# A change to a kernel

A Trainium2 kernel in raw Bass. Each change is traced through the code before it is run; then its result is given, and at the end why.

## The inputs

From the reference program:

~~~python
kernel_name = 'mk_gnn_resnorm_d4_gnn_r16_982e66'
~~~

The reference program's inputs, by name, type and shape:

~~~text
x: float32 [3125, 128]
src: int32 [103125]
dst: int32 [103125]
edge_type_3: int32 [103125]
L0_gnn_W: float32 [3, 128, 128]
L0_gnn_a_src: float32 [3, 128]
L0_gnn_a_dst: float32 [3, 128]
L0_gnn_b: float32 [3, 128]
L1_gnn_g_in: float32 [128]
L1_gnn_be_in: float32 [128]
L1_gnn_w1: float32 [128, 256]
L1_gnn_b1: float32 [256]
L1_gnn_g1: float32 [256]
L1_gnn_be1: float32 [256]
L1_gnn_w2: float32 [256, 128]
L1_gnn_b2: float32 [128]
L1_gnn_g2: float32 [128]
L1_gnn_be2: float32 [128]
L2_gnn_W: float32 [3, 128, 128]
L2_gnn_att_src: float32 [3, 4, 32]
L2_gnn_att_dst: float32 [3, 4, 32]
L2_gnn_bias: float32 [3, 128]
L2_gnn_rel_w: float32 [3]
L3_gnn_wq: float32 [128, 128]
L3_gnn_bq: float32 [128]
L3_gnn_wk: float32 [128, 128]
L3_gnn_bk: float32 [128]
L3_gnn_wv: float32 [128, 128]
L3_gnn_bv: float32 [128]
L3_gnn_wo: float32 [128, 128]
L3_gnn_bo: float32 [128]
L3_gnn_w1: float32 [128, 512]
L3_gnn_b1: float32 [512]
L3_gnn_w2: float32 [512, 128]
L3_gnn_b2: float32 [128]
L3_gnn_g1: float32 [128]
L3_gnn_be1: float32 [128]
L3_gnn_g2: float32 [128]
L3_gnn_be2: float32 [128]
~~~

## The kernel

This version passes the check below. Parts that the changes do not touch are left out, as marked.

~~~python
from contextlib import ExitStack
import concourse.bass as bass
from concourse import mybir
F32 = mybir.dt.float32
F16 = mybir.dt.float16
BF16 = mybir.dt.bfloat16
I32 = mybir.dt.int32
U32 = mybir.dt.uint32
ALU = mybir.AluOpType
ACT = mybir.ActivationFunctionType
AX = mybir.AxisListType
N = 3125
P = 125
NB = N // P
D = 128
PAD = 128
ROWS = 128
# ... lines 18 to 47 left out
def prepare(nc, K, S):
# ... lines 49 to 51 left out
    with ExitStack() as ctx:
        sb = lambda name, shape, dt: ctx.enter_context(nc.sbuf_tensor(name, shape, dt))
# ... lines 54 to 59 left out
        above = shared_room[:].bitcast(F16)[:, 0:NCH // SUB * NG].rearrange("p (c g) -> p c g", c=NCH // SUB)
        ones = sb("ones16", [P, P], F16)
# ... lines 62 to 69 left out
        seen = sb("seen", [P, DG, WIN * CH], F16)
# ... lines 71 to 73 left out
        order = sb("order", [P, NG], F16)
        ki = sb("ki", [P, GE], I32)
        pi = sb("pi", [P, PAD, 2], I32)
# ... lines 77 to 85 left out
        with nc.Block() as block:
# ... lines 87 to 112 left out
            def _(pool):
# ... lines 114 to 124 left out
                pool.iota(pi[:], [[1, PAD], [0, 2]], channel_multiplier=0).then_inc(iotas, 1)
# ... lines 126 to 134 left out
            def _(v):
# ... lines 136 to 167 left out
                for n, (c0, c1) in enumerate(((0, CUT), (CUT, P))):
                    v.tensor_tensor(picked[:, c0:c1], K.ps[0:P, 5 + n, 0:(c1 - c0) * DG].rearrange("p (c j) -> p c j", j=DG),
                                    K.ident[0:P, c0:c1].unsqueeze(2).to_broadcast([P, c1 - c0, DG]),
# ... lines 171 to 202 left out
                ins = v.tensor_tensor(cols, cols, gb[:].unsqueeze(2).to_broadcast([P, DG, WIN * CH]), ALU.subtract)
                ins.then_inc(based, 1)
                v.wait_ge(based, 1)
                link(v.tensor_scalar(seen[:], cols, float(GW), None, ALU.is_lt, ALU.add, accum_out=found[:, 0:1]))
                link(v.tensor_scalar(seen[:], cols, 0.0, None, ALU.is_lt, ALU.add, accum_out=found[:, 1:2]))
# ... lines 208 to 214 left out
                v.tensor_scalar(K.wide[0:1, :], found[0:1, 3:4], float(E), None, ALU.is_lt)
            @block.scalar
            def _(act):
                act.wait_ge(made, 1)
                for tile in (K.stage[:].rearrange("p a r h d -> p (a r h d)"), K.total[:].rearrange("p a h d -> p (a h d)")):
                    tile = tile.rearrange("p (n w) -> p n w", w=320)
                    act.activation(tile, K.zeros[:, 0:320].unsqueeze(1).to_broadcast([ROWS, tile.shape[1], 320]), ACT.Copy)
# ... lines 222 to 250 left out
def count_edges(nc, K, S):
# ... lines 252 to 256 left out
    with ExitStack() as ctx:
        sb = lambda name, shape, dt: ctx.enter_context(nc.sbuf_tensor(name, shape, dt))
        lo1 = sb("lo1", [P, P // DG, PAD, WIN], BF16)
        col1 = sb("col1", [P, SLOTS, GE], BF16)
        stage, total = K.stage, K.total
        lo_wide = lo1[:].rearrange("p s l w -> p (s l w)")[:, 0:SLOTS * PAD].rearrange("p (s l) -> p s l", l=PAD)
# ... lines 263 to 265 left out
        with nc.Block() as block:
            @block.gpsimd
            def _(pool):
                with pool.Fori(0, NB) as i:
                    pool.wait_ge(moved, 5 * i + 7)
                    for own in [stage[0:P, bass.ds(i % STAGES, 1), r, bass.ds(i, 1), 0:P] for r in range(R)] + \
                            [total[0:P, bass.ds(i % 2, 1), bass.ds(i, 1), 0:P]]:
                        own = own.rearrange("p a h d -> p (a h) d")
                        pool.tensor_tensor(own, own, K.ident16[0:P, 0:P].unsqueeze(1), ALU.add).then_inc(diag, 1)
            @block.vector
            def _(v):
                wide = v.value_load(K.wide[0:1, 0:1], min_val=0, max_val=1)
                with v.If(wide < 1):
                    with v.Fori(0, NB) as i:
                        for b in range(P // DG):
                            v.wait_ge(counted, i * (P // DG) + b + 1)
                            if b % OHS == 0:
                                v.tensor_tensor(
                                    lo1[:, b:b + OHS], K.iota_pair[:].unsqueeze(1).to_broadcast([P, OHS, PAD, WIN]),
                                    K.window_lo[:, bass.ds(i * (P // DG) + b, OHS)].unsqueeze(2)
                                    .to_broadcast([P, OHS, PAD, WIN]), ALU.is_equal)
                            for w in range(WIN):
                                ins = v.tensor_scalar(
                                    col1[:, b % OHS * WIN + w], K.iota_col[:],
                                    K.window_col[:, bass.ds(i * (P // DG) + b, 1), w], None, ALU.is_equal)
                            ins.then_inc(hot, 1)
                with v.Else():
                    with v.Fori(0, NG // OHS) as i:
                        for s in range(OHS):
                            with v.Fori(0, STEPS) as c:
                                v.wait_ge(wide_used, i * (OHS * STEPS) + s * STEPS + c + 1)
                                base = K.group_base[:, bass.ds(i * OHS + s, 1)]
                                for w in range(SLOTS):
                                    v.tensor_scalar(lo_wide[:, w], K.iota_col[:, 0:PAD],
                                                    K.keys[:, bass.ds(c * SLOTS + w, 1), 0], None, ALU.is_equal)
                                    ins = v.tensor_scalar(col1[:, w], K.iota_col[:], base,
                                                          K.keys[:, bass.ds(c * SLOTS + w, 1), 1],
# ... lines 303 to 305 left out
            def _(pe):
                pe.sem_inc(counted, OHS)
                pe.sem_inc(moved, 1)
                def add_up(i, n, own=True):
# ... lines 310 to 312 left out
                    for half, (h0, h1) in enumerate(HALVES):
                        for r in range(R):
                            ins = pe.matmul(K.ps[0:P, OHS + half, 0:(h1 - h0) * NB], K.ident16[0:P, 0:P],
                                            stage[0:P, bass.ds(slot, 1), r, h0:h1, bass.ds(25 * q, 25)]
# ... lines 317 to 353 left out
            def _(act):
                act.sem_inc(taken, OHS)
                def move_total(i, n):
# ... lines 357 to 360 left out
                    for half, (h0, h1) in enumerate(HALVES):
                        ins = act.activation(total[0:P, bass.ds(slot, 1), h0:h1, 25 * q:25 * q + 25]
# ... lines 363 to 366 left out
                with act.Fori(0, NB) as i:
                    act.wait_ge(stored, 64 * i + 64)
                    for b in range(P // DG):
                        act.wait_ge(counted, i * (P // DG) + b + 1 + OHS)
                        dst = stage[0:P, bass.ds(i % STAGES, 1), :, :, DG * b:DG * (b + 1)]
# ... lines 372 to 378 left out
            def _(sp):
                sp.sem_inc(stored, 64 * STAGES)
                with sp.Fori(0, NB) as i:
                    sp.wait_ge(diag, 4 * i + 4)
                    sp.wait_ge(stored, 64 * i + 64 * STAGES)
                    for r in range(R):
                        sp.dma_start(K.counts[r, :, bass.ds(i, 1)].rearrange("p a h d -> p (a h d)"),
                                     stage[:, bass.ds(i % STAGES, 1), r].rearrange("p a h d -> p (a h d)")).then_inc(stored, 16)
                    sp.dma_start(K.counts_all[:, bass.ds(i, 1)].rearrange("p a h d -> p (a h d)"),
                                 total[:, bass.ds(i % 2, 1)].rearrange("p a h d -> p (a h d)")).then_inc(stored, 16)
# ... lines 389 to 414 left out
def batch_norm(nc, K, S, tag, z, out, g=None, b=None, relu=False, rows=None, bias=None):
    with ExitStack() as ctx:
        sb = lambda name, shape, dt: ctx.enter_context(nc.sbuf_tensor(tag + name, shape, dt))
# ... lines 418 to 422 left out
        with nc.Block() as block:
# ... lines 424 to 434 left out
            def _(v):
                link = Chain(v, own)
                for m in range(7):
                    if rows is not None and m % 2 == 0:
                        dst, got = bank(v, m)
                        v.tensor_scalar(dst, got, 1.0 if bias is None else bias, None,
                                        ALU.mult if bias is None else ALU.add).then_inc(filled_v, 1)
# ... lines 442 to 460 left out
            def _(act):
                if rows is not None:
                    for m in range(1, 7, 2):
                        dst, got = bank(act, m)
                        act.activation(dst, got, ACT.Identity, bias=0.0 if bias is None else bias).then_inc(filled_a, 1)
# ... lines 466 to 468 left out
                act.activation(out[:, 1700:N], z[:, 1700:N], ACT.Relu if relu else ACT.Identity,
                               bias=sc[:, 1:2], scale=sc[:, 0:1])
@phase
def rows_norm(nc, K, S, tag, x, cols=None, dst=None, store=None):
    PIECES = ((0, 12), (12, 20), (20, NB))
    by_act = lambda k: k < 16 or k == 24
    with ExitStack() as ctx:
        sb = lambda name, shape, dt: ctx.enter_context(nc.sbuf_tensor(tag + name, shape, dt))
# ... lines 477 to 484 left out
        with nc.Block() as block:
# ... lines 486 to 503 left out
            def _(v):
# ... lines 505 to 516 left out
                def scale(p):
# ... lines 518 to 527 left out
                for p in range(3):
                    if p < 2:
                        statistics(p + 1)
                    scale(p)
# ... lines 532 to 537 left out
            def _(act):
                for p, (k0, k1) in enumerate(PIECES):
# ... lines 540 to 542 left out
                    for k in range(k0, k1):
                        if by_act(k):
                            act.activation(x[:, k], read(k), ACT.Identity, bias=shift[:, k:k + 1],
                                           scale=mv[:, k, 1:2]).then_inc(by_a, 1)
# ... lines 547 to 561 left out
class Scores:
    def __init__(self, sb, S, H, F, hx, rooms):
# ... lines 564 to 573 left out
        self.mv = sb("mv", [P, NB, (4 if H == 1 else 6) * H * F], F16)
        self.top = sb("top", [P, 1], F32)
        self.thr = sb("thr", [P, 2, NB, H], F32)
# ... lines 577 to 588 left out
    def move_and_exp(self, act, K):
# ... lines 590 to 594 left out
        act.activation(self.u[:, 1], self.asg[:], ACT.Exp, scale=0.2).then_inc(self.ur, 1)
# ... lines 596 to 603 left out
    def factors(self, v, link):
        H, F, FH, hx, u, val, thr, gmax = self.H, self.F, D // self.H, self.hx, self.u, self.val, self.thr, self.gmax
# ... lines 606 to 609 left out
        link(ins)
        a_s = hx[:, :, D:D + H]
        v.tensor_reduce(gmax[:, 0, 0:H], a_s.rearrange("p b h -> p h b"), AX.X, ALU.max).then_inc(self.mx, 1)
        v.tensor_reduce(gmax[:, 0, H:H + 1], self.piece[:], AX.X, ALU.max).then_inc(self.mx, 1)
        link(v.tensor_scalar(thr[:, 0], a_s, -1.0, None, ALU.mult))
        link(v.tensor_scalar(thr[:, 1], a_s, -STEEP, None, ALU.mult))
        v.wait_ge(self.mxr, 1)
        G = gmax[:, 1, 0:H].unsqueeze(1).to_broadcast([P, NB, H])
        v.tensor_tensor(self.asg[:], a_s, G, ALU.subtract).then_inc(self.asr, 1)
        link(v.tensor_scalar(self.top[:], gmax[:, 1, H:H + 1], TINY, None, ALU.max))
        link(v.reciprocal(self.sv[:, 0:1], self.top[:]))
        link(v.tensor_scalar(self.sv[:, 1:2], self.sv[:, 0:1], TOP, None, ALU.mult))
        if F > FH + 1:
            link(v.memset(val[:, :, :, :, 0, F - 1:F], 1.0))
            link(v.memset(val[:, :, :, :, 1, F - 1:F], self.sign))
        v.wait_ge(self.ur, 2)
        link(v.tensor_scalar(u[:, 2:4], u[:, 0:2], self.sv[:, 1:2], None, ALU.mult))
    def addends(self, v, link):
        H = self.H
        G = self.gmax[:, 1, 0:H].unsqueeze(1).to_broadcast([P, NB, H])
        link(v.tensor_tensor(self.t[:], self.hx[:, :, D + H:D + 2 * H], G, ALU.add))
        v.tensor_scalar(self.tm[:, :, :, 1], self.t[:], 0.8, 0.0, ALU.mult, ALU.min).then_inc(self.tr, 1)
        v.tensor_scalar(self.tm[:, :, :, 0], self.t[:], -0.8, 0.0, ALU.mult, ALU.min).then_inc(self.tr, 1)
    def values(self, v, q):
        H, FH, s = self.H, D // self.H, slice(5 * q, 5 * q + 5)
        h4 = self.hx[:, s, 0:D].rearrange("p b (h f) -> p b h f", h=H)
        ub = lambda i: self.u[:, i, s].unsqueeze(3).to_broadcast([P, 5, H, FH])
        val = self.val[:, q % self.rooms]
        v.tensor_scalar(val[:, :, :, 0, FH:FH + 1], self.u[:, 1, s].unsqueeze(3), TOP, None, ALU.mult
                        ).then_inc(self.vals_ready, 1)
        v.tensor_scalar(val[:, :, :, 1, FH:FH + 1], self.u[:, 0, s].unsqueeze(3), self.sign * TOP, None, ALU.mult
                        ).then_inc(self.vals_ready, 1)
        v.tensor_tensor(val[:, :, :, 0, 0:FH], h4, ub(3), ALU.mult).then_inc(self.vals_ready, 1)
        v.scalar_tensor_tensor(val[:, :, :, 1, 0:FH], h4, self.sign, ub(2), ALU.mult,
                               ALU.mult).then_inc(self.vals_ready, 1)
    def low(self, v, q):
        s = slice(5 * q, 5 * q + 5)
        v.wait_ge(self.part, q + 1)
        v.tensor_tensor(self.parts[:, s, :, 1], self.val[:, q % self.rooms].rearrange("p b h a f -> p b h (a f)"),
                        self.parts[:, s, :, 0], ALU.subtract).then_inc(self.ready, 1)
@phase
def layer_one(nc, K, S, tag, k, counts, z, degree=False):
    F, AHEAD = D + 2, 3
    VALUES_AFTER, LOW_AFTER = {1: 2, 5: 3, 10: 4}, {3: 1, 8: 2, 13: 3, 18: 4}
    HIGH_AFTER = {1: 1, 4: 2, 9: 3, 14: 4}
    with ExitStack() as ctx:
# ... lines 656 to 662 stand in the diff
        msk = sb("msk", [P, 5, 5, PAD], F16)
        sel = sb("sel", [P, 5, 2, 5, PAD], F16)
        tmp = sb("tmp", [P, 5, F], F32)
        landed = [S(f"{tag}_landed{c}") for c in range(5)]
        (padded, mready, turns, below, masked, used, full, half, drained, root) = (S(tag + "_" + n) for n in (
            "padded", "mready", "turns", "below", "masked", "used", "full", "half", "drained", "root"))
        def sums_complete(eng, g, b):
            if b < 4:
                eng.wait_ge(full, 4 * g + b + 1)
            else:
                eng.wait_ge(used, 25 * g + 50)
# ... lines 674 to 680 stand in the diff
            def _(sp):
                for c in range(5):
                    sp.dma_start(ct[:, c], counts[:, 0:5, 5 * c:5 * c + 5]).then_inc(landed[c], 16)
                with sp.Fori(1, 5) as g:
                    first = sp.snap(5 * g)
                    ready_first(sp, first)
                    for c in range(5):
                        sp.wait_ge(used, 25 * g + 5 * c + 5)
                        sp.dma_start(ct[:, c], counts[:, bass.ds(first, 5), 5 * c:5 * c + 5]).then_inc(landed[c], 16)
            @block.scalar
            def _(act):
# ... lines 692 to 699 stand in the diff
                    act.sem_inc(turns, 1)
                    act.activation(tmp[:, b], K.ps[0:P, b, 0:F], ACT.Copy,
                                   scale=Q.c[:, bass.ds(5 * g + b, 1), 0, 0]).then_inc(half, 1)
                Q.move_and_exp(act, K)
                for m in range(7):
                    n = min(4, NB - 4 * m)
                    act.wait_ge(Q.adp, m + 1)
                    act.activation(ad[:, 4 * m:4 * m + n, 0:P], K.ps[0:P, m, 0:n * P].rearrange("p (b c) -> p b c", c=P),
# ... lines 708 to 714 stand in the diff
                    step(0, s)
                    if s in HIGH_AFTER:
                        Q.high(act, HIGH_AFTER[s])
                for s in range(AHEAD):
                    step(1, s)
                for b in range(5):
                    drain(0, b)
                with act.Fori(1, 4) as g:
                    for s in range(AHEAD, NB):
                        step(g, s)
                    for s in range(AHEAD):
                        step(g + 1, s)
                    for b in range(5):
                        drain(g, b)
                for s in range(AHEAD, NB):
                    step(4, s)
                for b in range(5):
                    drain(4, b)
                if degree:
                    act.wait_ge(root, 1)
                    act.activation(K.dinv[:], K.dinv[:], ACT.Sqrt).then_inc(root, 1)
            @block.vector
            def _(v):
                link = Chain(v, Q.own)
                v.sem_inc(drained, 5)
                v.sem_inc(below, 5)
                def products(g, s):
# ... lines 742 to 748 stand in the diff
                    v.tensor_tensor(sel[:, s % 5, 1], ct[0:P, s // 5, :, s % 5], sel[:, s % 5, 0], ALU.subtract
                                    ).then_inc(masked, 1)
                def step(g, s):
                    products(g, s)
                    rest(*((g, s - 1) if s else (g - 1, NB - 1)))
                def drain(g, b):
                    sums_complete(v, g, b)
                    v.wait_ge(half, 5 * g + b + 1)
                    if degree:
                        v.tensor_copy(K.dinv[:, bass.ds(5 * g + b, 1)], K.ps[0:P, b, F - 1:F])
                        v.tensor_copy(K.dinv2[:, bass.ds(5 * g + b, 1)], K.ps[0:P, b, 2 * F - 1:2 * F])
                    v.scalar_tensor_tensor(num[:, bass.ds(5 * g + b, 1)].rearrange("p a f -> p (a f)"),
                                           K.ps[0:P, b, F:2 * F], Q.c[:, bass.ds(5 * g + b, 1), 0, 1], tmp[:, b],
                                           ALU.mult, ALU.add).then_inc(drained, 1)
                Q.factors(v, link)
                Q.values(v, 0)
# ... lines 765 to 770 stand in the diff
                    if s in VALUES_AFTER:
                        Q.values(v, VALUES_AFTER[s])
                    if s in LOW_AFTER:
                        Q.low(v, LOW_AFTER[s])
                for s in range(AHEAD):
                    step(1, s)
                v.wait_ge(Q.ur, 3)
                for b in range(5):
                    drain(0, b)
                with v.Fori(1, 4) as g:
                    for s in range(AHEAD, NB):
                        step(g, s)
                    for s in range(AHEAD):
                        step(g + 1, s)
                    for b in range(5):
                        drain(g, b)
                for s in range(AHEAD, NB):
                    step(4, s)
                rest(4, NB - 1)
                for b in range(5):
                    drain(4, b)
                v.wait_ge(drained, 30)
                if degree:
                    link(v.tensor_tensor(K.dinv[:], K.dinv[:], K.dinv2[:], ALU.add))
                    v.tensor_scalar(K.dinv[:], K.dinv[:], 1.0, None, ALU.max).then_inc(root, 1)
                link(v.reciprocal(rden[:], num[:, :, D]))
                link(v.tensor_scalar(rden[:], rden[:], Q.top[:], None, ALU.mult))
                v.tensor_tensor(z[0:P], num[:, :, 0:D], rden[:].unsqueeze(2).to_broadcast([P, NB, D]), ALU.mult)
                if degree:
                    v.wait_ge(root, 2)
                    v.reciprocal(K.dinv[:], K.dinv[:])
            @block.tensor
            def _(pe):
                Q.project(pe, K, k)
                for m in range(7):
                    w = min(500, N - 500 * m)
                    pe.wait_ge(Q.projv, (NB - 1 - m) // 7 * 7 + m + 1)
                    pe.matmul(K.ps[0:P, m, 0:w], K.wext[:, k, D + 1:D + 2].to_broadcast([D, P]),
                              K.zT[:, 500 * m:500 * m + w], start=True, stop=True).then_inc(Q.adp, 1)
                pe.sem_inc(used, 25)
                def turn(g, first):
                    for s in range(NB):
                        if s % 5 == 0:
                            pe.wait_ge(landed[s // 5], 16 * g + 16)
                            if first:
                                pe.wait_ge(Q.ready, s // 5 + 1)
                        pe.wait_ge(masked, 25 * g + s + 1)
                        for b in range(5):
                            if s == 0:
                                if first:
                                    pe.wait_ge(Q.adt, b + 1)
                                pe.wait_ge(drained, 5 * g + b + 1)
                                pe.matmul(K.ps[:, b, 0:2 * F], K.zeros[0:P, 0:128], K.zeros[0:P, 0:2 * F], start=True,
                                          stop=True)
                            for a in range(2):
                                for p in range(2):
                                    ins = pe.matmul(K.ps[:, b, a * F:(a + 1) * F], sel[:, s % 5, a, b],
                                                    Q.mv[:, s, (2 * p + a) * F:(2 * p + a + 1) * F],
                                                    start=False, stop=False, skip_group_check=True)
                            if s == NB - 1 and b < 4:
                                ins.then_inc(full, 1)
                        ins.then_inc(used, 1)
                turn(0, True)
                with pe.Fori(1, 5) as g:
                    turn(g, False)
@phase
def layer_heads(nc, K, S, tag, k, counts, r):
    H, F, AHEAD = 4, 33, 3
    HF = H * F
    VALUES_AFTER, LOW_AFTER = {3: 2, 8: 3, 13: 4}, {2: 1, 6: 2, 11: 3, 16: 4}
    HIGH_AFTER = {4: 2, 9: 3, 14: 4}
    by_act = lambda s: list(range(2 if s % 8 == 7 else 1, H))
    masks = [sum(len(by_act(i)) for i in range(s)) for s in range(NB + 1)]
    with ExitStack() as ctx:
        sb = lambda name, shape, dt: ctx.enter_context(nc.sbuf_tensor(tag + name, shape, dt))
        hx = sb("hx", [P, NB, D + 8], F32)
        num = hx[:].rearrange("p b f -> p (b f)")[:, 0:NB * HF].rearrange("p (b h f) -> p b h f", b=NB, h=H)
        Q = Scores(sb, lambda n: S(tag + "_" + n), H, F, hx, 2)
        ct = sb("ct", [ROWS, 5, 5, 5, PAD], F16)
        ad = sb("ad", [P, 2, H, 5 * PAD], F32)
        sel = sb("sel", [P, 5, H, 5, PAD], F16)
        spread = K.ps[0:P].rearrange("p (h k) f -> p h (k f)", h=H)[:, :, 0:5 * PAD].rearrange("p h (b d) -> p h b d", d=PAD)
        ROUNDS = [(5 + 4 * m, 5 + m % 3) for m in range(5)]
        adr = ad[0:H, 1].rearrange("p h d -> p (h d)")[:, 0:20 * PAD].rearrange("p (b d) -> p b d", d=PAD)
        msk = sb("msk", [P, 5, 3, 5, PAD], F16)
        tmp = sb("tmp", [P, 2, 2 * HF], F32)
        rden = sb("rden", [P, NB, 4], F32)
        landed = [S(f"{tag}_landed{c}") for c in range(5)]
        (padded, adst, ad_landed, masked, used, full, scaled, drained, mready, turns) = (
            S(tag + "_" + n) for n in ("padded", "adst", "ad_landed", "masked", "used", "full", "scaled", "drained",
                                       "mready", "turns"))
        with nc.Block() as block:
# ... lines 863 to 869 stand in the diff
            def _(sp):
                for c in range(5):
                    sp.dma_start(ct[:, c], counts[:, 0:5, 5 * c:5 * c + 5]).then_inc(landed[c], 16)
                sp.wait_ge(padded, 1)
                sp.wait_ge(Q.adt, 9)
                sp.dma_start(K.ad_rows[0:H, 5:NB], adr).then_inc(adst, 16)
                sp.wait_ge(adst, 16)
                with sp.Fori(1, 5) as g:
                    slot, first = sp.snap(g % 2), sp.snap(5 * g)
                    made, had = sp.snap(25 * g + 1), sp.snap(16 * g)
                    ready_first(sp, slot, first, made, had)
                    sp.wait_ge(used, made)
                    sp.wait_ge(ad_landed, had)
                    sp.dma_start(ad[:, bass.ds(slot, 1)].rearrange("p a h d -> p (a h) d"),
                                 K.ad_rows[0:H, bass.ds(first, 5)].rearrange("h b d -> h (b d)").partition_broadcast(P)
                                 ).then_inc(ad_landed, 16)
                    for c in range(5):
                        sp.wait_ge(used, 25 * g + 5 * c + 5)
                        sp.dma_start(ct[:, c], counts[:, bass.ds(first, 5), 5 * c:5 * c + 5]).then_inc(landed[c], 16)
            @block.scalar
            def _(act):
                act.sem_inc(ad_landed, 16)
                def step(g, s):
# ... lines 893 to 901 stand in the diff
                    act.wait_ge(Q.adp, h + 1)
                    act.activation(ad[:, 0, h].rearrange("p (b d) -> p b d", d=PAD)[:, :, 0:P], spread[:, h, :, 0:P],
                                   ACT.Copy).then_inc(Q.adt, 1)
# ... lines 905 to 911 stand in the diff
                    if s in HIGH_AFTER:
                        Q.high(act, HIGH_AFTER[s])
                    if s < 5:
                        b0, bank = ROUNDS[s]
                        act.wait_ge(Q.adp, 5 + s)
                        act.activation(adr[:, b0 - 5:b0 - 1, 0:P], K.ps[0:H, bank, 0:500].rearrange("p (b c) -> p b c", c=P),
                                       ACT.Copy).then_inc(Q.adt, 1)
                with act.Fori(1, 5) as g:
                    act.wait_ge(ad_landed, 16 * g + 16)
                    for s in range(NB):
                        step(g, s)
            @block.vector
            def _(v):
                link = Chain(v, Q.own)
                v.sem_inc(drained, 5)
                v.sem_inc(masked, 5)
                wr = K.relw[0:P, 3 + r:4 + r]
                def step(g, s):
                    n, c = len(by_act(s)), ct[0:P, s // 5, :, s % 5]
                    v.wait_ge(ad_landed, 16 * g + 16)
                    v.wait_ge(landed[s // 5], 16 * g + 16)
# ... lines 933 to 943 stand in the diff
                    for p in range(2):
                        if p == 1:
                            v.wait_ge(Q.ready, 3 * q + 1)
                        v.tensor_scalar(Q.mv[:, s, (4 + p) * HF:(5 + p) * HF].rearrange("p b (h f) -> p b h f", h=H),
                                        Q.parts[:, s, :, p].rearrange("p b h (a f) -> p b h a f", a=2)[:, :, :, 1],
                                        -1.0, None, ALU.mult).then_inc(Q.ready, 1)
                def drain(g):
                    for b in range(6):
                        if b < 4:
                            v.wait_ge(full, 4 * g + b + 1)
                        elif b == 4:
                            v.wait_ge(used, 25 * g + 50)
                        if b < 5:
                            v.tensor_tensor(tmp[:, b % 2].rearrange("p (x f) -> p x f", f=F),
                                            K.ps[0:P, b, 0:2 * HF].rearrange("p (x f) -> p x f", f=F),
                                            Q.c[:, bass.ds(5 * g + b, 1)].rearrange("p b h a -> p (b h a)").unsqueeze(2)
                                            .to_broadcast([P, 2 * H, F]), ALU.mult).then_inc(drained, 1)
                        if b > 0:
                            v.wait_ge(drained, 5 * g + b + 5)
                            t4 = tmp[:, (b - 1) % 2].rearrange("p (h a f) -> p h a f", h=H, a=2)
                            v.tensor_tensor(num[:, bass.ds(5 * g + b - 1, 1)].rearrange("p b h f -> p (b h) f"),
                                            t4[:, :, 0], t4[:, :, 1], ALU.add).then_inc(scaled, 1)
                            v.wait_ge(scaled, 5 * g + b)
                if r == 0:
                    bias = K.rows[0:P, 0:D]
                    link(v.tensor_scalar(bias, bias, wr, None, ALU.mult))
                    for i in range(1, R):
                        link(v.scalar_tensor_tensor(bias, K.rows[0:P, i * D:(i + 1) * D], K.relw[0:P, 3 + i:4 + i], bias,
                                                    ALU.mult, ALU.add))
                    link(v.tensor_tensor(K.x[:], K.x[:], bias.unsqueeze(1).to_broadcast([P, NB, D]), ALU.add))
                Q.factors(v, link)
                Q.values(v, 0)
# ... lines 976 to 982 stand in the diff
                    if s in VALUES_AFTER:
                        Q.values(v, VALUES_AFTER[s])
                    if s in LOW_AFTER:
                        low(LOW_AFTER[s])
                for s in range(AHEAD):
                    step(1, s)
                v.wait_ge(Q.ur, 3)
                drain(0)
                with v.Fori(1, 4) as g:
                    for s in range(AHEAD, NB):
                        step(g, s)
                    for s in range(AHEAD):
                        step(g + 1, s)
                    drain(g)
                for s in range(AHEAD, NB):
                    step(4, s)
                drain(4)
                v.wait_ge(scaled, 25)
                link(v.reciprocal(rden[:], num[:, :, :, 32]))
                link(v.tensor_scalar(rden[:], rden[:], wr, Q.top[:], ALU.mult, ALU.mult))
                link(v.tensor_tensor(num[:, :, :, 0:32], num[:, :, :, 0:32],
                                     rden[:].unsqueeze(3).to_broadcast([P, NB, 4, 32]), ALU.mult))
                x4 = K.x[:].rearrange("p b (h f) -> p b h f", h=4)
                v.tensor_tensor(x4, x4, num[:, :, :, 0:32], ALU.add)
            @block.tensor
            def _(pe):
                Q.project(pe, K, k)
                for h in range(H):
                    pe.wait_ge(Q.projv, min(23 + 2 * h, NB))
                    wide = K.wext[:, k, D + H + h:D + H + h + 1].to_broadcast([D, P])
                    pe.matmul(spread[:, h, 0:4, 0:P], wide, K.zT[:, 0:4 * P], start=True, stop=True)
                    pe.matmul(spread[:, h, 4, 0:P], wide, K.zT[:, 4 * P:5 * P], start=True, stop=True).then_inc(Q.adp, 1)
                def addend_rows(m):
                    b0, bank = ROUNDS[m]
                    pe.wait_ge(Q.adt, 4 if m < 3 else m + 2)
                    pe.matmul(K.ps[0:H, bank, 0:500], K.wext[:, k, D + H:D + 2 * H], K.zT[:, P * b0:P * b0 + 500],
                              start=True, stop=True).then_inc(Q.adp, 1)
                for m in range(3):
                    addend_rows(m)
                pe.sem_inc(used, 25)
                def turn(g, first):
                    for s in range(NB):
                        if s % 5 == 0:
                            pe.wait_ge(landed[s // 5], 16 * g + 16)
                            if first:
                                pe.wait_ge(Q.ready, 3 * (s // 5) + 3)
                        pe.wait_ge(masked, 25 * g + s + 6)
                        vs = Q.mv[:, s]
                        for b in range(5):
# ... lines 1032 to 1037 left out
                            for h in range(H):
                                for p in range(2):
                                    pe.matmul(K.ps[:, b, 2 * h * F:2 * (h + 1) * F], sel[:, s % 5, h, b],
                                              vs[:, (h * 2 + p) * 2 * F:(h * 2 + p + 1) * 2 * F],
                                              start=False, stop=False, skip_group_check=True)
                            for p in range(2):
                                ins = pe.matmul(K.ps[:, b, 0:2 * HF].rearrange("p (h a f) -> p h a f", h=H, a=2)[:, :, 1],
                                                ct[0:P, s // 5, b, s % 5],
# ... lines 1046 to 1055 left out
class Split:
# ... lines 1057 to 1077 left out
    def high(self, act, q):
        s = slice(5 * q, 5 * q + 5)
        act.wait_ge(self.scaling, 1)
        act.activation(self.parts[:, s, 0, 0:D], self.val[:, s], ACT.Copy, scale=self.factor[:]).then_inc(self.part, 1)
# ... lines 1082 to 1088 left out
def gather_rows(nc, K, S, tag, ct, parts, span, rows, terms=None):
    made, taken, used, full, drained = (S(tag + "_" + n) for n in ("made", "taken", "used", "full", "drained"))
    landed = [S(f"{tag}_landed{c}") for c in range(5)]
    with ExitStack() as ctx:
        sb = lambda name, shape, dt: ctx.enter_context(nc.sbuf_tensor(name, shape, dt))
        Q = Split(sb, S, tag, rows, parts, span)
        with nc.Block() as block:
            @block.sync
            def _(sp):
                for c in range(5):
                    sp.dma_start(ct[:, c], K.counts_all[:, 0:5, 5 * c:5 * c + 5]).then_inc(landed[c], 16)
                with sp.Fori(1, 5) as g:
                    for c in range(5):
                        sp.wait_ge(used, 5 * g + c + 1)
                        sp.dma_start(ct[:, c], K.counts_all[:, bass.ds(5 * g, 5), 5 * c:5 * c + 5]).then_inc(landed[c], 16)
# ... lines 1104 to 1111 left out
            def _(pe):
# ... lines 1113 to 1125 left out
                def turn(g, first):
                    for s in range(NB):
# ... lines 1128 to 1131 left out
                        for b in range(5):
                            if s == 0:
                                pe.wait_ge(drained, 5 * g + b + 1)
                            for p in range(2):
                                ins = pe.matmul(K.ps[:, b, 0:D], ct[0:P, s // 5, b, s % 5], parts[:, s, p],
# ... lines 1137 to 1145 left out
            def _(v):
                link = Chain(v, Q.own)
                v.sem_inc(drained, 5)
                if terms is None:
                    for bank in range(7):
                        b0, b1 = 4 * bank, min(4 * bank + 4, NB)
                        v.wait_ge(made, b1)
                        v.tensor_tensor(rows[:, b0:b1], K.ps[0:P, bank, 0:(b1 - b0) * D].rearrange("p (b f) -> p b f", f=D),
                                        K.dinv[:, b0:b1].unsqueeze(2).to_broadcast([P, b1 - b0, D]), ALU.mult
# ... lines 1155 to 1171 left out
                with v.Fori(0, 5) as g:
                    for b in range(5):
# ... lines 1174 to 1177 left out
                        v.tensor_scalar(rows[:, bass.ds(5 * g + b, 1)].rearrange("p a f -> p (a f)"), K.ps[0:P, b, 0:D],
                                        K.dinv[:, bass.ds(5 * g + b, 1)], span, ALU.mult, ALU.mult).then_inc(drained, 1)
@phase
def attend_to_keys(nc, K, S, tag, ct, parts, span, qkv, att):
# ... lines 1182 to 1186 left out
    with ExitStack() as ctx:
        sb = lambda name, shape, dt: ctx.enter_context(nc.sbuf_tensor(tag + name, shape, dt))
        cT = sb("cT", [128, 5, 5, PAD], F16)
# ... lines 1190 to 1194 left out
        (turned, moved, used, drained, cleared, own, mult, red, centred, exped, turns) = (S(tag + "_" + n) for n in (
            "turned", "moved", "used", "drained", "cleared", "own", "mult", "red", "centred", "exped", "turns"))
        made, taken, unit = (S(tag + "_" + n) for n in ("made", "taken", "unit"))
        landed = [S(f"{tag}_landed{g}") for g in range(5)]
        Q = Split(sb, S, tag + "q", qkv[:, :, D:2 * D], parts, span)
        T16 = K.ps[:].bitcast(F16)
        with nc.Block() as block:
            @block.sync
            def _(sp):
                for g in range(5):
                    sp.dma_start(ct[:, g], K.counts_all[:, 5 * g:5 * g + 5, 0:5]).then_inc(landed[g], 16)
                with sp.Fori(1, 5) as c:
                    for g in range(5):
                        sp.wait_ge(turned, 25 * c + 5 * g + 5)
                        sp.dma_start(ct[:, g], K.counts_all[:, 5 * g:5 * g + 5, bass.ds(5 * c, 5)]).then_inc(landed[g], 16)
# ... lines 1210 to 1215 left out
            def _(pe):
# ... lines 1217 to 1226 left out
                def turn(c, first):
                    for n in range(25 + LAG):
                        if n < 25:
# ... lines 1230 to 1233 left out
                            for b in range(5):
                                ins = pe.transpose(T16[:, 5 + n % 3, b * PAD:b * PAD + P], ct[0:P, g, b, j],
# ... lines 1236 to 1255 left out
            def _(act):
                def move(c, n):
                    act.wait_ge(turned, 25 * c + n + 26)
                    act.wait_ge(used, 25 * c + n + 1)
                    act.activation(cT[:, n % 5, :, 0:P], T16[:, 5 + n % 3, 0:5 * PAD]
                                   .rearrange("p (b s) -> p b s", s=PAD)[:, :, 0:P], ACT.Copy).then_inc(moved, 1)
# ... lines 1262 to 1278 left out
            def _(v):
# ... lines 1280 to 1283 left out
                bias = K.rows[0:P, ROW_QKV:NROW]
                for b in range(NB):
                    v.wait_ge(made, b + 1)
                    v.tensor_tensor(qkv[:, b], K.ps[0:P, b % 8, 0:3 * D], bias, ALU.add).then_inc(taken, 1)
# ... lines 1288 to 1295 left out
                with v.Fori(0, 5) as c:
                    link = Chain(v, own, LINKS * c)
                    heads = lambda first, b: qkv[:, bass.ds(5 * c + b, 1), first:first + D] \
                        .rearrange("p a (h d) -> p (a h) d", h=H)
                    v.wait_ge(used, 25 * c + 30)
                    for b in range(5):
                        v.tensor_scalar(cnt[:, b:b + 1], K.ps[0:P, b, D:W], -1.0, 1.0, ALU.add, ALU.max)
                        v.scalar_tensor_tensor(kl[:, b], K.ps[0:P, b, 0:D], span,
                                               qkv[:, bass.ds(5 * c + b, 1), D:2 * D].rearrange("p a f -> p (a f)"),
# ... lines 1305 to 1307 left out
                    link(v.tensor_tensor(kl[:], kl[:], cnt[:].unsqueeze(2).to_broadcast([P, 5, D]), ALU.mult))
                    for b in range(6):
                        if b < 5:
                            v.wait_ge(red, 10 * c + b + 1)
                            v.tensor_tensor(pr[:, b % 2].rearrange("p (h g d) -> p h g d", h=H, g=H),
                                            heads(0, b).unsqueeze(2).to_broadcast([P, H, H, DH]),
                                            kl[:, b].rearrange("p (g d) -> p g d", g=H).unsqueeze(1)
                                            .to_broadcast([P, H, H, DH]), ALU.mult).then_inc(mult, 1)
# ... lines 1316 to 1321 left out
                    v.tensor_tensor(s[:], s[:], m[:].unsqueeze(3).to_broadcast([P, 5, H, H]),
# ... lines 1323 to 1326 left out
                    link(v.tensor_tensor(s[:], s[:], m[:].unsqueeze(3).to_broadcast([P, 5, H, H]), ALU.mult))
                    for b in range(6):
                        if b < 5:
                            v.wait_ge(red, 10 * c + b + 6)
                            v.tensor_tensor(pr[:, b % 2].rearrange("p (h d g) -> p h d g", h=H, d=DH),
                                            s[:, b].unsqueeze(2).to_broadcast([P, H, DH, H]),
                                            qkv[:, bass.ds(5 * c + b, 1), 2 * D:3 * D]
                                            .rearrange("p a (d g) -> p a d g", d=DH)
                                            .to_broadcast([P, H, DH, H]), ALU.mult).then_inc(mult, 1)
                        if b > 0:
                            v.wait_ge(mult, 10 * c + 5 + b)
                            v.tensor_reduce(att[:, bass.ds(5 * c + b - 1, 1)].rearrange("p a (h d) -> p (a h) d", h=H),
# ... lines 1339 to 1342 left out
def linear_columns(nc, K, S, tag, outs):
# ... lines 1344 to 1346 left out
    with nc.Block() as block:
        @block.tensor
        def _(pe):
            for n, ((dst, terms, bias, func, add), m) in enumerate(steps):
# ... lines 1351 to 1359 left out
        def _(act):
            for n, ((dst, terms, bias, func, add), m) in enumerate(steps):
                if on_act[n]:
                    w = min(500, N - 500 * m)
                    act.wait_ge(done, n + 1)
                    act.activation(dst[:, 500 * m:500 * m + w], K.ps[:, n % 8, 0:w], func or ACT.Identity,
                                   bias=bias).then_inc(taken_a, 1)
        @block.vector
        def _(v):
            for n, ((dst, terms, bias, func, add), m) in enumerate(steps):
                if not on_act[n]:
# ... lines 1371 to 1373 left out
                    if add is None:
                        v.tensor_scalar(dst[:, s], K.ps[:, n % 8, 0:w], bias, None, ALU.add).then_inc(taken_v, 1)
                    else:
                        v.scalar_tensor_tensor(dst[:, s], K.ps[:, n % 8, 0:w], bias, add[:, s], ALU.add,
                                               ALU.add).then_inc(taken_v, 1)
STEEP = 1.0e8
# ... lines 1380 to 1388 left out
ROW_QKV = 3 * D + 3
NROW = ROW_QKV + 3 * D
class Names:
    pass
def build(nc, args, out):
# ... lines 1394 to 1398 left out
    with ExitStack() as ctx:
        sb = lambda name, shape, dt: ctx.enter_context(nc.sbuf_tensor(name, shape, dt))
# ... lines 1401 to 1403 left out
        K.counts = nc.dram_tensor("counts", [R, ROWS, NB, NB, PAD], F16)
        K.counts_all = nc.dram_tensor("counts_all", [ROWS, NB, NB, PAD], F16)
        K.edge_keys = nc.dram_tensor("edge_keys", [2 * E], F32)
        K.ad_rows = nc.dram_tensor("ad_rows", [4, NB, PAD], F32)
# ... lines 1408 to 1420 left out
        K.ident16 = sb("ident16", [128, 128], F16)
# ... lines 1422 to 1424 left out
        with nc.cleanup_on_exit():
            with ExitStack() as c2:
                sb2 = lambda name, shape, dt: c2.enter_context(nc.sbuf_tensor(name, shape, dt))
                K.keys = sb2("keys", [P, NCH, 2], F32)
                K.group_base = sb2("group_base", [P, NG], F32)
                K.iota_col = sb2("iota_col", [P, GE], F16)
                K.iota_pair = sb2("iota_pair", [P, PAD, WIN], F16)
                K.window_lo = sb2("window_lo", [P, NG, WIN], F16)
                K.window_col = sb2("window_col", [P, NG, WIN], F32)
                K.wide = sb2("wide", [1, 1], I32)
                K.stage = sb2("stage", [ROWS, STAGES, R, NB, PAD], F16)
                K.total = sb2("total", [ROWS, 2, NB, PAD], F16)
# ... lines 1437 to 1439 left out
        for l in range(3):
            tag = f"g{l}"
            with nc.cleanup_on_exit(), nc.sbuf_tensor(tag + "z", [P, NB, D], F32) as z:
                layer_one(nc, K, tag, l, K.counts_all, z, degree=(l == 0))
                batch_norm(nc, K, tag + "b", K.zT, K.zT, relu=True, rows=z, bias=col("b0", l))
        with nc.cleanup_on_exit():
            rows_norm(nc, K, "ln0", K.x, cols=K.zT, dst=K.zT)
        with nc.cleanup_on_exit(), ExitStack() as c2:
            sb2 = lambda name, shape, dt: c2.enter_context(nc.sbuf_tensor(name, shape, dt))
            z = sb2("z1", [P, NB, D], F32)
            parts = sb2("parts1", [P, NB, 2, D], F16)
            span = sb2("span1", [P, 1], F32)
            ct = sb2("ct1", [ROWS, 5, 5, 5, PAD], F16)
# ... lines 1453 to 1455 left out
            gather_rows(nc, K, "c1", ct, parts, span[:], z[:])
# ... lines 1457 to 1460 left out
            gather_rows(nc, K, "c2", ct, parts, span[:], z[:], [(wide[:, j], w2[:, j]) for j in range(2)])
            batch_norm(nc, K, "b3", K.zT, K.zT, col("g2"), col("be2"), relu=True, rows=z, bias=col("b2"))
# ... lines 1463 to 1468 left out
        with ExitStack() as c2:
            sb2 = lambda name, shape, dt: c2.enter_context(nc.sbuf_tensor(name, shape, dt))
            att = sb2("att3", [P, NB, D], F32)
            with ExitStack() as c3:
                sb3 = lambda name, shape, dt: c3.enter_context(nc.sbuf_tensor(name, shape, dt))
                qkv = sb3("qkv", [P, NB, 3 * D], F32)
                parts = sb3("parts3", [P, NB, 2, D + 1], F16)
                span = sb3("span3", [P, 1], F32)
                ct = sb3("ct3", [ROWS, 5, 5, 5, PAD], F16)
                attend_to_keys(nc, K, "c3", ct, parts, span[:], qkv, att)
            with ExitStack() as c3:
                sb3 = lambda name, shape, dt: c3.enter_context(nc.sbuf_tensor(name, shape, dt))
# ... lines 1481 to 1523 left out
~~~

## The check

Each version is built for the chip and then run in the instruction-level simulator with its race detector on. The run must end, and the outputs must be finite and agree with the reference within bounds. A version can fail by a data race, a semaphore race, a deadlock, NaN or inf, wrong values, a read of memory that it has not written, or a refusal by the build. The simulator fills memory that was never written with NaN and refuses most reads of bytes that still belong to an earlier tile. The race detector takes semaphore waits and drains, with what follows from them, as order. Queue order serves between TensorE's matmuls and transposes, except in the row-tile case below; on another engine it does not order a compute instruction's write after an earlier compute instruction's read, whatever the distance. It also counts as data races, when nothing orders them, two engines on one PSUM bank and 32-partition quadrant, reads included; two matmuls from different row tiles of one tiling mode into one bank and quadrant; and two Pool instructions in which different Q7 cores both read or both write the same 16 partitions, the cores being counted from each operand's start partition. A wait on an engine's compute instruction covers its earlier compute instructions. Most reads of SBUF or PSUM bytes last written under another tensor's name are refused, padding included.

## Change 1, to the kernel above

~~~diff
--- before.py
+++ after.py
@@ -656,7 +656,7 @@
         sb = lambda name, shape, dt: ctx.enter_context(nc.sbuf_tensor(tag + name, shape, dt))
         hx = sb("hx", [P, NB, D + 8], F32)
         Q = Scores(sb, lambda n: S(tag + "_" + n), 1, F, hx, 5)
-        ad = sb("ad", [P, NB, PAD], F32)
+        ad = sb("ad", [P, NB, P], F32)
         ct = sb("ct", [ROWS, 5, 5, 5, PAD], F16)
         num = sb("num", [P, NB, F], F32)
         rden = sb("rden", [P, NB], F32)
@@ -674,7 +674,7 @@
         with nc.Block() as block:
             @block.gpsimd
             def _(pool):
-                pool.memset(ad[:, :, P:PAD], 0.0).then_inc(padded, 1)
+                pool.memset(msk[:, :, :, P:PAD], 0.0).then_inc(padded, 1)
                 pool.wait_ge(Q.mx, 2)
                 pool.partition_all_reduce(Q.gmax[:, 1], Q.gmax[:, 0], P, bass.bass_isa.ReduceOp.max).then_inc(Q.mxr, 1)
             @block.sync
@@ -692,8 +692,8 @@
                 def step(g, s):
                     act.wait_ge(below, 25 * g + s + 1)
                     act.sem_inc(turns, 1)
-                    act.activation(msk[:, s % 5], ad[:, bass.ds(5 * g, 5)], ACT.Sigmoid, bias=Q.thr[:, 1, s, 0:1],
-                                   scale=-STEEP).then_inc(mready, 1)
+                    act.activation(msk[:, s % 5, :, 0:P], ad[:, bass.ds(5 * g, 5), 0:P], ACT.Relu,
+                                   bias=Q.thr[:, 1, s, 0:1], scale=-STEEP).then_inc(mready, 1)
                 def drain(g, b):
                     sums_complete(act, g, b)
                     act.wait_ge(drained, 5 * g + b + 1)
@@ -708,7 +708,6 @@
                                    ACT.Copy).then_inc(Q.adt, 1)
                 Q.high(act, 0)
                 Q.exp_of_addends(act)
-                act.wait_ge(padded, 1)
                 act.wait_ge(Q.adt, 7)
                 act.wait_ge(Q.ur, 3)
                 for s in range(NB):
@@ -742,7 +741,7 @@
                     v.wait_ge(used, 25 * g + s + 21)
                     v.wait_ge(landed[s // 5], 16 * g + 16)
                     v.wait_ge(mready, 25 * g + s + 1)
-                    v.tensor_tensor(sel[:, s % 5, 0], msk[:, s % 5], ct[0:P, s // 5, :, s % 5], ALU.mult
+                    v.tensor_tensor(sel[:, s % 5, 0], msk[:, s % 5], ct[0:P, s // 5, :, s % 5], ALU.min
                                     ).then_inc(below, 1)
                 def rest(g, s):
                     v.wait_ge(below, 25 * g + s + 6)
@@ -765,6 +764,7 @@
                 Q.addends(v, link)
                 Q.values(v, 1)
                 Q.low(v, 0)
+                v.wait_ge(padded, 1)
                 products(0, 0)
                 for s in range(1, NB):
                     step(0, s)
@@ -863,7 +863,8 @@
             @block.gpsimd
             def _(pool):
                 pool.memset(adr[:, :, P:PAD], 0.0).then_inc(padded, 1)
-                pool.memset(ad[:, 0].rearrange("p h (b d) -> p (h b) d", d=PAD)[:, :, P:PAD], 0.0).then_inc(padded, 1)
+                pool.memset(sel[:, :, 0:2, :, P:PAD], 0.0).then_inc(padded, 1)
+                pool.memset(msk[:, :, :, :, P:PAD], 0.0).then_inc(padded, 1)
                 pool.wait_ge(Q.mx, 2)
                 pool.partition_all_reduce(Q.gmax[:, 1], Q.gmax[:, 0], P, bass.bass_isa.ReduceOp.max).then_inc(Q.mxr, 1)
             @block.sync
@@ -893,9 +894,9 @@
                     act.wait_ge(masked, 25 * g + s + 1)
                     act.sem_inc(turns, 1)
                     for n, h in enumerate(by_act(s)):
-                        act.activation(msk[:, s % 5, n], ad[:, bass.ds(g % 2, 1), h]
-                                       .rearrange("p a (b d) -> p (a b) d", d=PAD),
-                                       ACT.Sigmoid, bias=Q.thr[:, 1, s, h:h + 1],
+                        act.activation(msk[:, s % 5, n, :, 0:P], ad[:, bass.ds(g % 2, 1), h]
+                                       .rearrange("p a (b d) -> p (a b) d", d=PAD)[:, :, 0:P],
+                                       ACT.Relu, bias=Q.thr[:, 1, s, h:h + 1],
                                        scale=-STEEP).then_inc(mready, 1)
                 Q.move_and_exp(act, K)
                 for h in range(H):
@@ -905,7 +906,6 @@
                 Q.high(act, 0)
                 Q.exp_of_addends(act)
                 Q.high(act, 1)
-                act.wait_ge(padded, 2)
                 act.wait_ge(Q.adt, 4)
                 for s in range(NB):
                     step(0, s)
@@ -933,11 +933,12 @@
                     v.wait_ge(used, 25 * g + s + 21)
                     for h in range(H - n):
                         v.scalar_tensor_tensor(
-                            sel[:, s % 5, h], ad[:, bass.ds(g % 2, 1), h].rearrange("p a (b d) -> p (a b) d", d=PAD),
-                            Q.thr[:, 0, s, h:h + 1], c, ALU.is_lt, ALU.mult)
+                            sel[:, s % 5, h, :, 0:P],
+                            ad[:, bass.ds(g % 2, 1), h].rearrange("p a (b d) -> p (a b) d", d=PAD)[:, :, 0:P],
+                            Q.thr[:, 0, s, h:h + 1], c[:, :, 0:P], ALU.is_lt, ALU.mult)
                     v.wait_ge(mready, masks[NB] * g + masks[s + 1])
                     v.tensor_tensor(sel[:, s % 5, H - n:H], msk[:, s % 5, 0:n],
-                                    c.unsqueeze(1).to_broadcast([P, n, 5, PAD]), ALU.mult).then_inc(masked, 1)
+                                    c.unsqueeze(1).to_broadcast([P, n, 5, PAD]), ALU.min).then_inc(masked, 1)
                 def low(q):
                     s = slice(5 * q, 5 * q + 5)
                     Q.low(v, q)
@@ -976,7 +977,7 @@
                 Q.addends(v, link)
                 Q.values(v, 1)
                 low(0)
-                v.wait_ge(padded, 2)
+                v.wait_ge(padded, 3)
                 v.wait_ge(Q.adt, 4)
                 for s in range(NB):
                     step(0, s)
~~~

### Trace

Step 1. Inventory of the hunks.
- layer_one: `ad` goes from [P, NB, PAD] to [P, NB, P] F32.
- layer_one Pool: the memset moves from `ad` pad columns to `msk[:, :, :, P:PAD]`, still +1 on `padded`.
- layer_one ACT step: output `msk[:, s % 5, :, 0:P]`, input `ad[..., 0:P]`, Sigmoid becomes Relu with the same bias and `scale=-STEEP`.
- layer_one ACT: `wait_ge(padded, 1)` is removed.
- layer_one vector: `ALU.mult` becomes `ALU.min`, and `wait_ge(padded, 1)` is added before `products(0, 0)`.
- layer_heads Pool: the pad memset of `ad` slot 0 is replaced by memsets of the `sel` heads 0:2 pads and the `msk` pads. `padded` ends at 3.
- layer_heads ACT: the same Relu, columns 0:P, and `wait_ge(padded, 2)` is removed.
- layer_heads vector: `scalar_tensor_tensor` covers 0:P only, mult becomes min on the ACT heads, and the wait becomes `padded` 3.

Step 2. layer_one, `ad` at width P. The fill is `ad[:, 4 * m:4 * m + n, 0:P]` for m = 0..6 with n = 4, and 1 at m = 6, so 25 blocks of 125 columns are written. The reads take `bass.ds(5 * g, 5), 0:P`; at g = 4 these are blocks 20..24. No printed line reads past column 124. The tensor shrinks by 25·3·4 = 300 bytes, so space is not at risk.

Step 3. layer_one, pads of `msk`. The vector reads `msk[:, s % 5]`, which is [P, 5, 128]. Columns 0..124 come from ACT and 125..127 from Pool, both under the name `msk`. Could the vector read first? It waits `padded` 1 before `products(0, 0)` and `mready` 25g+s+1 in each product. ACT never writes the pads, so they stay 0 through all reuses of the five slots. Pool and ACT write disjoint columns, so the removed ACT wait guarded nothing that remains. The wait on `below` in the ACT step still guards slot reuse: step (g, s) needs 25g+s+1, with a preload of 5, hence the product of five steps earlier.

Step 4. Pads of `sel` in layer_one. min(0, ct pad) is 0 for a zero or positive pad. The count staging is cleared from `K.zeros` in `prepare`, and the whole rows are sent by DMA. `sel[:, s % 5, 1]` is ct minus that, so it is finite. All 128 columns are written before the matmuls read them.

Step 5. layer_heads, `padded`. Pool's three memsets raise it to 1, 2, 3 in queue order. SP waits for 1, which belongs to the `adr` memset, the one it needs, and `Q.adt` 9 covers ACT's rows. The vector waits for 3 before step 0, which covers both `sel` and `msk`.

Step 6. layer_heads, which pads of `sel` each head needs. `by_act(s)` is heads 1, 2, 3, or heads 2, 3 when s % 8 == 7. The vector's own heads are therefore 0, or 0 and 1. Pool zeroed exactly heads 0:2 in all five slots. Head 1 is on other steps written across all 128 columns by the min, with 0 in the pads. At s = 7 (slot 2) head 1 is written in 0:P only, and its pads are 0 from Pool or from s = 2. Heads 2 and 3 are always full width. `msk` rooms 0..2 are all memset.

Step 7. `ad` in layer_heads. Slot 0 in turn 0 has unwritten pads, but both readers now stop at P. From g = 1 the DMA fills the full width from `K.ad_rows`, whose pads come from `adr`, memset before the `padded` 1 wait. Closed by the two `[:, :, 0:P]` slices.

Step 8. Shapes of the memsets. `msk[:, :, :, :, P:PAD]` is [P, 5, 3, 5, 3] and `sel[:, :, 0:2, :, P:PAD]` is [P, 5, 2, 5, 3]. Each has four free dimensions. The Trainium skill's SBUF page describes a 4-D element layout with the channel count held separately, so four free dimensions fit. Adjacent dimensions also fold: the `msk` case to 75 by 3, and the `sel` case to 5 by 10 by 3. No refusal follows. The two memsets touch different tensors, and DVE min is an ordinary ALU operation.

Step 9. Mathematics of Relu with min. ACT computes func(scale·in + bias) with bias = `thr[:, 1]` = -STEEP·a_s, so the argument is -1e8·(ad + a_s). When ad + a_s > 0 it is negative and Relu gives 0; min with the count gives 0, as before. When the sum is below 0 by more than count/1e8, the value exceeds the count and min gives the count, as before. Near zero the split is fractional, and `sel[1] = ct - sel[0]` keeps the total, with exp(x) and exp(0.2x) nearly equal there. Values agree if min sees the large number or infinity.

Step 10. Range of what is stored. `msk` is `sb("msk", [P, 5, 5, PAD], F16)` in layer_one and F16 in layer_heads. fp16 tops out at 65504. With `STEEP = 1.0e8`, a sum of -0.1 gives 1e7 and -1 gives 1e8. Any sum below about -6.6e-4 overflows. Is there a clamp between the fp32 result and the write? The call has none: `ACT.Relu` is unbounded above and the min comes only in the next engine's instruction. The old Sigmoid kept the same argument in 0..1. So for nearly every negative score `msk` receives +inf, already at g = 0, s = 0 of the first layer.

Step 11. Does the infinity spread? min(+inf, count) is the finite count, so `sel` is finite and the matmuls and outputs stay finite. The infinity lives only in `msk`. Whether it counts depends on the finiteness test on intermediate values or only on outputs, or on a saturating conversion; the Trainium skill does not say how ACT rounds an fp16 overflow.

Step 12. Weighing. Order, pads and shapes close: the riskiest new reads, the `msk` and `sel` pads, are closed by `v.wait_ge(padded, 1)` and `v.wait_ge(padded, 3)`. What remains is the certain fp16 overflow in the first mask of layer_one. The forecast is that infinity on the way is reported at that activation; should only outputs be tested, the version would give correct values and pass.

Verdict before the run: it produces NaN or inf (chance of passing: 37 in 100).

### Result

The version produced NaN or inf.

~~~text
NonfiniteError: g0msk has 38888 nonfinite elements, 48.61%
~~~

## Trying a fix

Step 10 found this fault. In `g0msk`, 38888 nonfinite elements are 48.61% of 80000, which is 125·5·128, one room of `msk`. The repair needs a 16-bit type that holds 1e8 times a score; `layer_heads` stores its Relu in an F16 `msk` too.

~~~diff
--- before.py
+++ after.py
@@ -661,5 +661,5 @@
         num = sb("num", [P, NB, F], F32)
         rden = sb("rden", [P, NB], F32)
-        msk = sb("msk", [P, 5, 5, PAD], F16)
+        msk = sb("msk", [P, 5, 5, PAD], BF16)
         sel = sb("sel", [P, 5, 2, 5, PAD], F16)
         tmp = sb("tmp", [P, 5, F], F32)
@@ -853,5 +853,5 @@
         ROUNDS = [(5 + 4 * m, 5 + m % 3) for m in range(5)]
         adr = ad[0:H, 1].rearrange("p h d -> p (h d)")[:, 0:20 * PAD].rearrange("p (b d) -> p b d", d=PAD)
-        msk = sb("msk", [P, 5, 3, 5, PAD], F16)
+        msk = sb("msk", [P, 5, 3, 5, PAD], BF16)
         tmp = sb("tmp", [P, 2, 2 * HF], F32)
         rden = sb("rden", [P, NB, 4], F32)
~~~

BF16 has the exponent range of fp32, so the products stay finite and `ALU.min` returns the count. Space is unchanged at 2 bytes per element. The min now mixes BF16 with F16 inputs; mixed inputs already occur, as in `Q.low`. Coarser rounding touches only fractional masks within count/1e8 of zero. A pad or ordering fault that the first one hid is the remaining, smaller risk. Chance of passing: 87 in 100.

The patched version passed the check.

The run confirms that with both `msk` tensors in BF16 the whole kernel ends with finite outputs that agree; it was not run on a chip. The patch cures the fault: the overflow is gone, not hidden, and Relu with `ALU.min` stays. It gives up mantissa bits in fractional masks. A 16-bit type keeps the space as it was, but it is not shown to be the only repair. The operand types of `Q.low` rest on left-out lines; a printed case of mixed inputs is the `scalar_tensor_tensor` of `layer_heads`, which takes the F32 `ad` and the F16 `ct`. No run tested the `layer_heads` hunk alone, so its need is not proven; the same unbounded Relu supports it.

## Why change 1 failed

The deciding rule, that an intermediate tensor such as `g0msk` may not hold nonfinite values when the simulator tests it, comes from the message; the range comes from the dtype in the code. Before the change, Sigmoid kept every value stored in `msk` within 0..1, so F16 was wide enough.

On a chip, min of infinity, or of a saturated value, with a count should be the count, so likely only the checker objects. Not run.

The trace in hindsight. The forecast was right, and step 10 decided it. Step 12's place for the report, "at that activation", does not fit the message: its count and percentage give 80000 elements, the size of the vector's full-width operand with pads, while ACT writes 125·5·125 = 78125. The check likely fired on the vector's read. Step 4's zero count pads rested partly on left-out lines. Step 11's doubts settle: intermediate tensors are tested, and the simulator's F16 store does not saturate. The patched version's pass also bears out the `padded` waits and the Relu with min arithmetic in the simulator.

To carry over. When a bounded activation is replaced by an unbounded one whose clamp comes in a later instruction, multiply the scale by plausible inputs and compare with the range of the intermediate tensor's dtype, even if the final value would be finite.
